# A change to a kernel

A Trainium2 kernel in raw Bass. Each change is traced through the code before it is run; then its result is given, and at the end why.

## The inputs

From the reference program:

~~~python
kernel_name = 'mk_xattn_ffn_d2_seqx_r4_f62e88'
~~~

The reference program's inputs, by name, type and shape:

~~~text
x: float32 [4, 1024, 256]
ctx_768: float32 [4, 64, 192]
mask_BxS2_bk0: bool [4, 64]
L0_xattn_W_q: float32 [256, 512]
L0_xattn_W_k: float32 [192, 512]
L0_xattn_W_v: float32 [192, 512]
L0_xattn_W_o: float32 [512, 256]
L0_xattn_b_o: float32 [256]
L0_ffn_Wr: float32 [256, 8]
L0_ffn_W1: float32 [8, 256, 1024]
L0_ffn_W2: float32 [8, 1024, 256]
L1_xattn_w_q: float32 [256, 1024]
L1_xattn_w_k: float32 [192, 1024]
L1_xattn_w_v: float32 [192, 1024]
L1_xattn_w_o: float32 [1024, 256]
L1_xattn_b_o: float32 [256]
L1_ffn_Wg: float32 [256, 8]
L1_ffn_W11: float32 [8, 256, 512]
L1_ffn_W12: float32 [8, 256, 512]
L1_ffn_W2: float32 [8, 512, 256]
~~~

## The kernel

This version passes the check below. Parts that the changes do not touch are left out, as marked.

~~~python
from contextlib import ExitStack
import numpy as np
import concourse.bass as bass
import concourse.mybir as mybir
from concourse.alu_op_type import AluOpType as ALU
F32 = mybir.dt.float32
F32R = mybir.dt.float32r
BF16 = mybir.dt.bfloat16
I32 = mybir.dt.int32
U8 = mybir.dt.uint8
ACT = mybir.ActivationFunctionType
AX = mybir.AxisListType
P = 128
B, SEQ, D = 4, 1024, 256
TOK = B * SEQ
NT = TOK // P
KC = D // P
KEYS, CTX, DH = 64, 192, 64
CP = CTX // 2
E = 8
EPS = 1e-5
BIG = -3.3895313892515355e38
G = 4
# ... lines 24 to 27 left out
T1 = 256
ROOM = TOK + T1
IDLE_ROW = E * ROOM
D1_ROWS = IDLE_ROW + T1
NT1 = (2 * TOK + E * (T1 - 1)) // T1
META = 4
DW = D + META
def is_int(v):
    return isinstance(v, (int, np.integer))
def wait(eng, sem, value):
    if not is_int(value) or value > 0:
        eng.wait_ge(sem, value)
class Chain:
    def __init__(self, eng, sem, round_, n):
        self.eng, self.sem, self.base, self.n, self.j = eng, sem, round_ * n, n, 0
    def __call__(self, ins):
        self.j += 1
        ins.then_inc(self.sem, 1)
        self.eng.wait_ge(self.sem, self.base + self.j)
    def end(self):
        assert self.j == self.n, (self.j, self.n)
class Steps:
    def __init__(self, eng, sem, start, steps, need=wait):
        self.eng, self.sem, self.start, self.steps, self.need, self.j = eng, sem, start, list(steps), need, 0
    def add_wait(self, sem, value):
        self.steps.insert(0, (sem, value))
    def more(self, n, hold=()):
        while n > 0 and self.steps:
# ... lines 56 to 61 left out
            if self.j:
                self.need(self.eng, self.sem, self.start + self.j)
            s().then_inc(self.sem, 1)
# ... lines 65 to 68 left out
def counted(base):
    def need(eng, sem, value):
        if not is_int(value) or value > 0:
            eng.wait_ge(sem, base.get(sem, 0) + value)
    return need
class Program:
# ... lines 75 to 84 left out
    def sem(self, name):
        return self.nc.alloc_semaphore(name=name)
    def both(self, name):
        if name not in self.shared:
            self.shared[name] = self.sem(name)
# ... lines 90 to 92 left out
def constants(p, ins):
# ... lines 94 to 96 left out
    p.x = p.sb("x", [P, NT, DW])
# ... lines 98 to 104 left out
    p.token = p.sb("token", [P, NT])
    p.iota_i = p.sb("iota_i", [P, NT], I32)
    p.tab = p.sb("tab", [P, 3, NT1], I32)
    p.own = p.sb("own", [P, NT1, 1])
    p.spare = p.sb("spare", [P, T1 // P, 1])
    p.shift = p.sb("shift", [P, T1 // P, 1])
    p.factor0 = p.sb("factor0", [P, NT])
    p.row0 = p.sb("row0", [P, NT], I32)
    p.next = p.sb("next_row", [P, 1, E])
    p.wr = [p.sb(f"wr{layer}", [P, KC, E]) for layer in range(2)]
    p.psum = p.keep.enter_context(p.nc.psum_tensor("psum", [P, 8, 512], F32))
    p.zero = p.at(167, "zero", [P, CAP // P * D])
    p.s_x = [p.sem(f"x_rows_loaded{q}") for q in range(4)]
    p.s_zero, p.s_zeroed = p.sem("zero_memset"), p.sem("zero_fill")
    p.s_const, p.s_sel, p.s_vec, p.s_head = (p.sem(n) for n in ("const_memset", "const_select", "const_vector", "first_head"))
    st = Stage()
    def loads(e):
        for q in range(4):
            t = slice(q * NT // 4, (q + 1) * NT // 4)
            e.dma_start(p.x[:, t, 0:D], ins["x"].rearrange("(t p) d -> p t d", p=P)[:, t, :]).then_inc(p.s_x[q], 16)
        e.wait_ge(p.s_zero, 1)
        for q in range(E):
            e.dma_start(p.d0[q * CAP:(q + 1) * CAP, :].rearrange("(p r) d -> p (r d)", p=P),
                        p.zero[:, :]).then_inc(p.s_zeroed, 16)
            r0, n = E * CAP + q * SEQ // 2, SEQ // 2
            e.dma_start(p.d0[r0:r0 + n, :].rearrange("(p r) d -> p (r d)", p=P),
                        p.zero[:, 0:n // P * D]).then_inc(p.s_zeroed, 16)
        e.dma_start(p.d1[IDLE_ROW:IDLE_ROW + T1, :].rearrange("(p r) d -> p (r d)", p=P),
                    p.zero[:, 0:T1 // P * DW]).then_inc(p.s_zeroed, 16)
        e.dma_start(p.out[TOK:TOK + T1, :].rearrange("(p r) d -> p (r d)", p=P),
                    p.zero[:, 0:T1 // P * D]).then_inc(p.s_zeroed, 16)
    def gpsimd(e):
# ... lines 137 to 144 left out
        e.iota(p.iota_i[:, :], pattern=[[P, NT]], base=0, channel_multiplier=1).then_inc(p.s_sel, 1)
    def vector(e):
        e.memset(p.zero[:, :], 0.0).then_inc(p.s_zero, 1)
# ... lines 148 to 154 left out
    st.loads, st.gpsimd, st.vector = loads, gpsimd, vector
    return st
ZEROED = 16 * (2 * E + 2)
VECTOR = 2 * E + 1
def attention_setup(p, layer, ins, base, before):
# ... lines 160 to 190 left out
    s_w, s_wo, s_zero, s_kv, s_kvc = (p.both(x) for x in ("ctx_wk_loaded", "wo_loaded", "vd_zero", "kv", "kv_copied"))
# ... lines 192 to 195 left out
    if layer == 0:
        s_keep, s_keep_u, s_masked = (p.sem(n + x) for x in ("keep", "mask_loaded", "masked"))
    else:
        s_kvst, s_k, s_v = (p.sem(n + x) for x in ("kv_stored", "k_loaded", "v_loaded"))
    need = counted(base)
# ... lines 201 to 205 left out
    KV_AT = {NT: range(0, 2), NT + 1: range(2, 5)}
# ... lines 207 to 218 left out
    def context_loads(e):
# ... lines 220 to 223 left out
        e.dma_start(ctxT[:, :, :], ins["ctxT"].rearrange("(c p) k -> p c k", p=CP)).then_inc(s_w, 16)
        e.dma_start(wk[:, :, :], ins[f"wk{layer}"].rearrange("(c p) n -> p c n", p=CP)).then_inc(s_w, 16)
# ... lines 226 to 238 left out
    def v_loads(e):
        need(e, s_zero, 1)
# ... lines 241 to 254 left out
    def gpsimd(e):
        if layer == 1:
            e.wait_ge(before.s_up, before.UPS * E)
        e.memset(vd[:, :, :, :], 0.0).then_inc(s_zero, 1)
# ... lines 259 to 262 left out
    def tensor_kv(e, units):
        for j in units:
            if j == 0:
                need(e, s_w, 32)
# ... lines 267 to 293 left out
    def tensor_n(e, b):
        if b == 0:
# ... lines 296 to 300 left out
            need(e, s_mlo, st.MS - 2)
# ... lines 302 to 317 left out
    def vector(e):
# ... lines 319 to 324 left out
        if layer == 0:
            for j in range(2 * PR):
# ... lines 327 to 330 left out
                else:
                    need(e, s_zero, 1)
# ... lines 333 to 358 left out
    st = Stage()
    st.v_loads = v_loads
    st.context_loads, st.loads, st.late_loads, st.gpsimd, st.vector = context_loads, loads, late_loads, gpsimd, vector
    st.tensor_kv, st.scalar_kv, st.kv_store = tensor_kv, scalar_kv, kv_store
    st.s_kvst = s_kvst if layer == 1 else None
    st.KV_AT, st.KV_AFTER = KV_AT, KV_AFTER
    st.tensor_m, st.tensor_n, st.scalar_m, st.scalar_n, st.vector_m, st.vector_n = \
        tensor_m, tensor_n, scalar_m, scalar_n, vector_m, vector_n
    st.m_hi, st.m_lo, st.n_hi, st.n_lo, st.masked = m_hi, m_lo, n_hi, n_lo, masked
    st.s_m, st.s_mlo, st.s_n, st.s_nlo, st.s_wr, st.s_next = s_m, s_mlo, s_n, s_nlo, s_wr, s_next
    st.s_masked = s_masked if layer == 0 else None
    st.MS, st.NS = 2 * PR, B * PR
    st.need = need
    st.done = {s_w: 32, s_wo: 16, s_zero: 1, s_kv: 2 * PR, s_kvc: 2 * PR, s_m: st.MS, s_mhi: st.MS, s_mlo: st.MS,
               s_n: st.NS, s_nhi: st.NS, s_nlo: st.NS, s_wv: 16, s_wq: 16, s_next: E, s_bo: 16, s_wr: 16, s_bohi: 2}
    return st
def attention(p, layer, ins, setup, base, before):
    ps = p.psum
    m_hi, m_lo, n_hi, n_lo, masked, wr = setup.m_hi, setup.m_lo, setup.n_hi, setup.n_lo, setup.masked, p.wr[layer]
    H = 8 if layer == 0 else 16
    CH = 1 if layer == 0 else 2
    RA = 5 if layer == 0 else 12
    NR = 18 if layer == 0 else 24
    PR, W = H // 2, H * KEYS
# ... lines 383 to 389 stand in the diff
    at = lambda kib, name, shape, dt=F32: p.at(kib, n + name, shape, dt)
    place = {"next": 95.25}
    def small(name, shape, dt=F32):
        t = at(place["next"], name, shape, dt)
        place["next"] += -(-int(np.prod(shape[1:])) * mybir.dt.size(dt) // 32) / 32
        assert layer == 1 or place["next"] <= 98
        return t
    xn = at(68, "xn", [P, 2, D])
    xT_hi, xT_lo = (at(k, x, [P, 2, KC, P], F32R) for k, x in ((70 + HALF, "xT_hi"), (72 + HALF, "xT_lo")))
    prob = [at(k, f"prob{j}", [P, W]) for j, k in enumerate((74 + HALF, 76 + HALF if layer == 0 else 164))]
    pT_hi, pT_lo = (at(k, x, [P, PR, P], F32R) for k, x in zip((78 + HALF, 80 + HALF) if layer == 0 else (146 + HALF, 150 + HALF), ("pT_hi", "pT_lo")))
    xfT = at(94.25 if layer == 0 else 154.25, "xfT", [P, KC, P])
    if layer == 1:
        place["next"] = 163
    nmx, sm, rc = (small(x, [P, 2, H, 1]) for x in ("neg_max", "sum", "rcp"))
    stats = small("stats", [P, 2, 2, 6])
    mv = small("mv", [P, 4, 2, 2])
    ve = small("var_eps", [P, 4, 2])
    rs = small("rstd", [P, 4, 2])
    nb2 = small("nb2", [P, 4])
    if layer == 1:
        assert place["next"] <= 164
        place["next"] = 155.25
    lg = small("lg", [P, 2 * G, E])
    sh, sh2, ex, a1, a2, pos = (small(x, [P, G, E]) for x in ("sh", "sh2", "ex", "a1", "a2", "pos"))
    oh, c12 = (small(x, [P, G, CH, E]) for x in ("oh", "c12"))
    oh_b = small("oh_b", [P, G, E], BF16)
    ranks = small("ranks", [P, G + 1, E])
    f1, r1, r2, r3, r4 = (small(x, [P, G, 1]) for x in ("f1", "r1", "r2", "r3", "r4"))
    if layer == 0:
        stage = at(82.25, "stage", [P, RING, D])
        own_row = small("own_row", [P, NT, 1])
    else:
        row1 = small("row1", [P, NT, CH], I32)
        rowf = small("rowf", [P, G, CH])
        num = small("num", [P, NT1, 1])
        num_i = small("num_i", [P, NT1], I32)
        num_t = small("num_t", [P, NT1])
        t_off = small("t_off", [P, E])
        upto = small("upto", [P, E, E])
        room = small("room", [P, E])
        first, ra = (small(x, [P, NT1, 1]) for x in ("first", "ra"))
# ... lines 432 to 439 stand in the diff
    s_got, s_cmb = [S(f"gathered{j}") for j in range(G)], S("combined")
    s_bn1, s_ag1, s_bn2, s_ag2 = S("stats1"), S("mean_var1"), S("stats2"), S("mean_var2")
    s_eps, s_rs, s_nb2 = S("var_eps"), S("rstd"), S("neg_mean2")
    s_xn, s_xT, s_xThi, s_xTlo = S("xn"), S("xT"), S("xT_hi"), S("xT_lo")
    s_sim, s_mx, s_exp, s_rcp, s_p = (S(x) for x in ("scores", "max", "exp", "reciprocal", "prob"))
    s_pT, s_pThi, s_pTlo, s_out, s_res = (S(x) for x in ("pT", "pT_hi", "pT_lo", "output", "residual"))
    s_xf, s_xfT, s_xfTc, s_lgp, s_lg = (S(x) for x in ("xf", "xfT", "xfT_copied", "logits", "logits_copied"))
    s_route, s_rexp, s_pos, s_posr = (S(x) for x in ("routing", "route_exp", "ranks", "ranks_copied"))
    s_scat, s_store = [S(f"scattered{j}") for j in range(RING)], [S(f"x_stored{j}") for j in range(4)]
    s_const = S("own_rows")
    S_BANK, T_BANK, O_BANK, X_BANK = 0, 4, 6, 7
    RANK0 = 256
    LOGITS = slice(RANK0 + (G + 1) * E, RANK0 + (G + 2) * E)
    ok = lambda t: 0 <= t < NT
    flat = lambda ap: ap.rearrange("p a b -> p (a b)")
    iters = range(FIRST, LAST)
    def scores_ps(t):
        return flat(ps[:, S_BANK + (t % 2) * NB:S_BANK + (t % 2 + 1) * NB, :])
    def pT_ps():
        return flat(ps[:, T_BANK:T_BANK + NB, :])
    def cnt(t):
# ... lines 461 to 474 stand in the diff
    def pair(t):
        return 0 if ok(t - 1) else 1, 2 if ok(t + 6) else 1
    def nrs(t):
# ... lines 478 to 500 stand in the diff
    def tensor(e, ahead=None):
        e.wait_ge(p.s_sel, 3)
        for t in iters:
            if ok(t + 8) and t < -4:
                setup.tensor_m(e, t + 8)
            if -4 <= t < 0:
                setup.tensor_n(e, t + 4)
            if t == -3:
                setup.need(e, setup.s_mlo, setup.MS)
                if layer == 0:
                    e.wait_ge(setup.s_masked, B)
            if t == 0:
                setup.need(e, setup.s_nlo, setup.NS)
                setup.need(e, setup.s_wr, 16)
            if ok(t):
                need(e, s_p, t + 1)
                need(e, s_pTlo, t)
                for r in range(PR):
                    mm = e.transpose(ps[:, T_BANK + r // 4, (r % 4) * P:(r % 4 + 1) * P],
                                     prob[t % 2][:, r * P:(r + 1) * P], p.ident[:, :])
                mm.then_inc(s_pT, 1)
            if ok(t + 4) or ok(t - 2):
# ... lines 523 to 536 left out
            if ok(t + 3):
                b = (t + 3) // (NT // B)
# ... lines 539 to 549 left out
                mm.then_inc(s_sim, 1)
# ... lines 551 to 554 left out
            if ok(t):
                b = t // (NT // B)
# ... lines 557 to 571 left out
            if g is not None:
                N = GROUPS[g][1] - GROUPS[g][0]
                need(e, s_route, g * NR + RA)
# ... lines 575 to 582 left out
    def scalar(e, ahead=None):
        for t in iters:
# ... lines 585 to 600 left out
            for g, (a, b) in enumerate(GROUPS):
                if t == rank_iter(g):
                    need(e, s_route, g * NR + 2)
                    e.activation(ex[:, 0:b - a, :], sh[:, 0:b - a, :], ACT.Exp).then_inc(s_rexp, 1)
            if ok(t + 2):
# ... lines 606 to 608 left out
                for h in range(H):
                    last = e.activation(prob[q][:, h * KEYS:(h + 1) * KEYS], scores_ps(t)[:, h * KEYS:(h + 1) * KEYS],
                                        ACT.Exp, bias=nmx[:, q, h, :], accum_out=sm[:, q, h, :])
                last.then_inc(s_exp, 1)
# ... lines 613 to 621 left out
    def gpsimd(e):
        def scatter(u):
            need(e, s_route, routed(u))
            need(e, s_xf, u + 1)
            for c in range(CH):
                dst = p.d0 if layer == 0 else p.d1
                idx = p.row0[:, u:u + 1] if layer == 0 else row1[:, u, c:c + 1]
                src = rows2(u) if layer == 0 else p.x[:, u, :]
                e.indirect_dma_start(dst[:, :], bass.IndirectOffsetOnAxis(ap=idx, axis=0),
# ... lines 631 to 634 left out
        for t in iters:
# ... lines 636 to 640 left out
            if layer == 1 and t == 1:
                setup.need(e, setup.s_n, setup.NS)
                e.iota(num_i[:, :], pattern=[[1, NT1]], base=0, channel_multiplier=0).then_inc(s_num, 1)
            if layer == 1 and ok(t + 8):
                need(e, s_cmb, cnt(t + 4))
                e.indirect_dma_start(got[:, t % G, :], None, p.d0[:, :],
                                     bass.IndirectOffsetOnAxis(ap=p.row0[:, t + 8:t + 9], axis=0)).then_inc(s_got[t % G], 16)
            if layer == 0 and t == LAG:
                e.wait_ge(p.s_zeroed, ZEROED)
            if t < NT - 3:
# ... lines 651 to 664 left out
            if t >= NT - 3:
                for u in scattered_at(t):
                    scatter(u)
    def routing(e, g):
        a, b = GROUPS[g]
# ... lines 670 to 674 left out
        l = lg[:, (g % 2) * G:(g % 2) * G + N, :]
# ... lines 676 to 700 left out
        else:
            w1, w2 = p.x[:, gs, D:D + 1], p.x[:, gs, D + 1:D + 2]
            steps += [lambda: TT(v(a2), v(ex), o2, ALU.mult),
# ... lines 704 to 707 left out
                      lambda: TT(w2, v(r3), w1, ALU.mult)]
# ... lines 709 to 728 left out
        return Steps(e, s_route, g * NR, steps, need)
    def plan_constants(q):
        need(q, s_num, 1)
        q.tensor_copy(num[:, :, 0], num_i[:, :]).then_inc(s_pc, 1)
        need(q, s_pc, 1)
        q.tensor_scalar(num_t[:, :], num[:, :, 0], float(T1), None, ALU.mult).then_inc(s_pc, 1)
        q.tensor_scalar(t_off[:, :], p.expert8[:, 0, :], -float(ROOM), float(T1 - 1), ALU.mult, ALU.add).then_inc(s_pc, 1)
        q.tensor_tensor(upto[:, :, :], p.expert8[:, :, :].to_broadcast([P, E, E]),
                        p.expert8[:, :, :].rearrange("p o e -> p e o").to_broadcast([P, E, E]), ALU.is_le).then_inc(s_pc, 1)
        for r in range(TC):
            q.tensor_scalar(p.spare[:, r, :], p.token[:, r:r + 1], float(TOK), None, ALU.add).then_inc(s_pc, 1)
            q.tensor_scalar(p.shift[:, r, :], p.token[:, r:r + 1], -1.0, float(T1), ALU.mult, ALU.add).then_inc(s_pc, 1)
    def plan(q):
        b0, b1 = ps[:, S_BANK, :], ps[:, S_BANK + 1, :]
        t_a, t_b = b0[:, 0:E].bitcast(I32), b0[:, 8:8 + E].bitcast(I32)
        t_n, t_s, own = b0[:, 16:16 + E], b0[:, 24:24 + E], b0[:, 32:32 + NT1]
        ra_p, f_p = b0[:, 80:80 + NT1], b0[:, 128:128 + NT1]
        prod = b0[:, 192:192 + E * E].rearrange("p (a b) -> p a b", a=E)
        cmp = b1[:, 0:NT1 * E].rearrange("p (a b) -> p a b", a=NT1)
        wide = lambda a: a[:, None, :].to_broadcast([P, NT1, E])
        q.tensor_copy(tail_i[:, :], p.next[:, 0, :]).then_inc(s_tab, 1)
        need(q, s_exp, NT)
        need(q, s_pc, 4 + 2 * TC)
# ... lines 752 to 758 stand in the diff
        c(q.tensor_reduce(own, cmp, AX.X, ALU.add))
        q.tensor_scalar(p.tab[:, 1, :], own, float(E - 1), None, ALU.min)
        q.tensor_scalar(ra_p, own, float(E - 1), None, ALU.min)
        c(q.tensor_scalar(ra[:, :, 0], own, float(E - 1), None, ALU.min))
        q.tensor_tensor(p.tab[:, 2, 2:NT1], ra_p[:, 2:NT1], ra[:, 0:NT1 - 2, 0], ALU.not_equal).then_inc(s_tab, 1)
        c(q.tensor_scalar(room[:, :], t_n, -float(T1), float(ROOM), ALU.mult, ALU.add))
        c(q.tensor_tensor(cmp, cmp, wide(room[:, :]), ALU.mult))
        c(q.tensor_reduce(f_p, cmp, AX.X, ALU.add))
        c(q.tensor_tensor(first[:, :, 0], f_p, num_t[:, :], ALU.add))
        q.tensor_scalar(p.tab[:, 0, :], first[:, :, 0], float(IDLE_ROW), None, ALU.min).then_inc(s_tab, 1)
        c(q.tensor_scalar(p.own[:, :, 0], own, -1.0, float(E), ALU.mult, ALU.add))
        c.end()
    def vector(e):
        e.wait_ge(p.s_vec, VECTOR)
        if layer == 0:
            e.tensor_scalar(own_row[:, :, 0], p.token[:, :], float(E * CAP), None, ALU.add).then_inc(s_const, 1)
        else:
            e.tensor_scalar(p.x[:, :, D + 2], p.token[:, :], -float(TOK + T1), None, ALU.add).then_inc(s_const, 1)
        need(e, s_const, 1)
        setup.need(e, setup.s_next, E)
        todo = []
        per = 3 if layer == 0 else 4
        for t in iters:
# ... lines 782 to 785 left out
            if t == 2 and layer == 1:
                e.memset(zero[:, :], 0.0).then_inc(s_zero, 1)
                plan_constants(e)
            if ok(t + 1):
                q = (t + 1) % 2
                need(e, s_exp, t + 2)
                need(e, s_p, cnt(t - 1))
                e.reciprocal(rc[:, q, :, :], sm[:, q, :, :]).then_inc(s_rcp, 1)
            need(e, s_out, cnt(t - 1))
            need(e, s_lgp, cnt(t - 3))
            g = rank_at(t - 1)
            if g is not None:
                need(e, s_pos, g + 1)
            if ok(t - 1):
                e.tensor_tensor(p.x[:, t - 1, 0:D], ps[:, O_BANK, 0:D], p.x[:, t - 1, 0:D], ALU.add).then_inc(s_res, 1)
            if g is not None:
                N = GROUPS[g][1] - GROUPS[g][0]
                e.tensor_copy(flat(ranks[:, 0:N + 1, :]), ps[:, O_BANK, RANK0:RANK0 + (N + 1) * E]).then_inc(s_posr, 1)
            if ok(t - 3):
                g = [a <= t - 3 < b for a, b in GROUPS].index(True)
                a, b = GROUPS[g]
                e.tensor_copy(lg[:, (g % 2) * G + t - 3 - a, :], ps[:, O_BANK, LOGITS]).then_inc(s_lg, 1)
                if t - 3 == b - 1:
# ... lines 809 to 815 stand in the diff
                    s.more(k, (s_rexp, s_posr) if t < rank_iter(g) else (s_posr,) if t == rank_iter(g) else ())
                    k -= s.j - before
                    if s.j < NR:
                        return
                    todo.pop(0)
            if ok(t + 2):
                need(e, s_sim, t + 3)
                e.tensor_reduce(nmx[:, t % 2, :, 0], scores_ps(t).rearrange("p (h k) -> p h k", h=H), AX.X,
                                ALU.max, negate=True).then_inc(s_mx, 1)
            if ok(t - 1):
                need(e, s_res, t)
                e.bn_stats(stats[:, t % 2, 0, :], p.x[:, t - 1, 0:D]).then_inc(s_bn2, 1)
            if ok(t):
                need(e, s_pThi, t + 1)
                e.tensor_tensor(flat(pT_lo[:, :, :]), pT_ps(), flat(pT_hi[:, :, :]).bitcast(F32),
                                ALU.subtract).then_inc(s_pTlo, 1)
            if ok(t - 1):
                need(e, s_bn2, t)
                e.bn_aggr(mv[:, t % 4, 0, :], stats[:, t % 2, 0, :]).then_inc(s_ag2, 1)
            x6 = p.x[:, t + 6, 0:D] if ok(t + 6) else None
            if ok(t + 6) and layer == 1:
                need(e, s_got[(t + 6) % G], 16 * ((t + 6) // G + 1))
                e.scalar_tensor_tensor(x6, got[:, (t + 6) % G, :], p.factor0[:, t + 6:t + 7], x6,
                                       ALU.mult, ALU.add).then_inc(s_cmb, 1)
            more(per - 2)
            if ok(t + 6) and layer == 0 and (t + 6) % (NT // 4) == 0:
                e.wait_ge(p.s_x[(t + 6) // (NT // 4)], 16)
            if ok(t + 6):
                need(e, s_cmb, t + 7 if layer == 1 else 0)
                e.bn_stats(stats[:, t % 2, 1, :], x6).then_inc(s_bn1, 1)
            more(1)
            if ok(t + 6):
                need(e, s_bn1, t + 7)
                e.bn_aggr(mv[:, t % 4, 1, :], stats[:, t % 2, 1, :]).then_inc(s_ag1, 1)
            more(1)
            if ok(t + 4):
                need(e, s_xThi, t + 5)
                need(e, s_xfTc, cnt(t - 2))
                e.tensor_tensor(flat(xT_lo[:, t % 2, :, :]), ps[:, X_BANK, 0:D],
                                flat(xT_hi[:, t % 2, :, :]).bitcast(F32), ALU.subtract).then_inc(s_xTlo, 1)
            more(2)
            if ok(t + 5):
                i = (t - 1) % 4
                need(e, s_rs, nrs(t - 1))
                need(e, s_xT, cnt(t + 3))
                e.tensor_scalar(xn[:, (t + 1) % 2, :], p.x[:, t + 5, 0:D], mv[:, i, 1, 0:1], rs[:, i, 1:2],
                                ALU.subtract, ALU.mult).then_inc(s_xn, 1)
            more(2)
        assert not todo
        if layer == 1:
# ... lines 866 to 872 stand in the diff
    st.done = {s: NT for s in (s_bn1, s_ag1, s_bn2, s_ag2, s_nb2, s_xn, s_xT, s_xThi, s_xTlo, s_sim, s_mx, s_exp, s_rcp, s_p,
                               s_pT, s_pThi, s_pTlo, s_out, s_res, s_xf, s_xfT, s_xfTc, s_lgp, s_lg)}
    st.done |= {s: nrs(LAST) for s in (s_eps, s_rs)}
    st.done |= {s: len(GROUPS) for s in (s_rexp, s_pos, s_posr)}
    st.done |= {s_scat[r]: 16 * CH * len(range(r, NT, RING)) for r in range(RING)}
    st.done |= {s_route: NR * len(GROUPS), s_const: 1}
    return st
def experts_capacity(p, ins, setup, rows_from):
    ps = p.psum
    FC, TC = F0 // P, CAP // P
    HALVES = ((0, 3), (3, 2))
    n = "E0_"
    at = lambda kib, name, shape, dt=F32: p.at(kib, n + name, shape, dt)
    pair = lambda name, k0, k1, shape: [at(k, f"{name}{j}", shape, F32R) for j, k in enumerate((k0, k1))]
    w1, w2 = at(98, "w1", [P, KC, F0]), at(106, "w2", [P, F0 // P, D])
    w1_hi, w1_lo = pair("w1_hi", 114, 0, [P, KC, F0]), pair("w1_lo", 122, 8, [P, KC, F0])
    w2_hi, w2_lo = pair("w2_hi", 130, 80.5, [P, FC, D]), pair("w2_lo", 138, 88.5, [P, FC, D])
    h_hi, h_lo = (at(k, x, [P, 2, FC, 3 * P], F32R) for k, x in ((16 + HALF, "h_hi"), (40 + HALF, "h_lo")))
    raw = at(64.5, "raw", [P, 2, KC * F1])
    raw_hi, raw_lo = (at(k, x, [P, KC * F1], F32R) for k, x in ((72.5, "raw_hi"), (76.5, "raw_lo")))
    xin = at(146, "xin", [P, TC, D])
    xT_hi, xT_lo = (at(k, x, [P, KC, CAP], F32R) for k, x in ((151 + HALF, "xT_hi"), (156 + HALF, "xT_lo")))
    y = at(162, "y", [P, 2, 3, D])
    S = lambda name: p.sem(n + name)
    s_w1, s_w2, s_x = S("w1_loaded"), S("w2_loaded"), S("x_loaded")
# ... lines 898 to 903 left out
    w2_d = ins["w2"].rearrange("e (m p) d -> p e m d", p=P)
# ... lines 905 to 918 left out
    def load_w2(q, e):
        wait(q, s_w2lo, e)
        q.dma_start(w2[:, :, :], w2_d[:, e, :, :]).then_inc(s_w2, 16)
    def load_x(q, e):
        wait(q, s_xT, TC * e)
        q.dma_start(xin[:, :, :], rows[:, e, :, :]).then_inc(s_x, 16)
# ... lines 925 to 933 left out
    def sync(q, kv_store, late, later):
        setup.need(q, setup.s_nlo, setup.NS)
        load_w1(q, 0)
        load_w2(q, 0)
        rows_from.need(q, rows_from.s_out, NT)
        for j in range(2):
            load_raw(q, 0, j)
        rows_from.rows_landed(q)
        load_x(q, 0)
        kv_store(q)
        load_w1(q, 1)
        load_w2(q, 1)
        for e in range(E):
            if e + 1 < E:
                load_x(q, e + 1)
            else:
                late(q)
            store_raw(q, e, 0)
            if e + 2 < E:
                load_w1(q, e + 2)
            if e + 1 < E:
                load_raw(q, e + 1, 0)
            store_raw(q, e, 1)
            if e == E - 1:
                later(q)
            if e + 2 < E:
                load_w2(q, e + 2)
            if e + 1 < E:
                load_raw(q, e + 1, 1)
            for h, (c0, cn) in enumerate(HALVES):
                q.wait_ge(s_y, TC * e + c0 + cn)
                q.dma_start(rows[:, e, c0:c0 + cn, :], y[:, h, 0:cn, :]).then_inc(s_st[h], 16)
    def transposes(q, e):
        q.wait_ge(s_x, 16 * (e + 1))
        wait(q, s_hlo, 2 * FC * e)
        for c in range(TC):
            for kc in range(KC):
                mm = q.transpose(ps[:, X_BANK + c, kc * P:(kc + 1) * P],
                                 xin[:, c, kc * P:(kc + 1) * P], p.ident[:, :])
            mm.then_inc(s_xT, 1)
    def tensor(q):
# ... lines 975 to 1007 left out
        def body(e, par, last=False):
# ... lines 1009 to 1011 left out
            if not last:
                transposes(q, e + 1)
            down(e, par, 1)
        pairs(q, lambda e, par: body(e, par, is_int(e) and e == E - 1))
    def scalar(q, kv, s_kvst):
        def split_w1(e, par):
            q.wait_ge(s_w1, 16 * (e + 1))
            wait(q, s_dn, TC * (e - 1))
            if is_int(e) and e == 1:
                q.wait_ge(s_kvst, 32)
            q.activation(w1_hi[par][:, :, :], w1[:, :, :], ACT.Copy).then_inc(s_w1hi, 1)
        def split_w2(e, par):
            q.wait_ge(s_w2, 16 * (e + 1))
            q.activation(w2_hi[par][:, :, :], w2[:, :, :], ACT.Copy).then_inc(s_w2hi, 1)
# ... lines 1026 to 1033 left out
        def hidden(e, h, last):
            cn = HALVES[h][1]
            for m in range(FC):
# ... lines 1037 to 1040 left out
                if m == 3 and (h == 0 or last):
# ... lines 1042 to 1051 left out
        def body(e, par, last=False):
            hidden(e, 0, last)
            hidden(e, 1, last)
            if not last:
# ... lines 1056 to 1059 left out
        pairs(q, lambda e, par: body(e, par, is_int(e) and e == E - 1))
    def vector(q):
# ... lines 1062 to 1078 left out
        def outputs(e, par, h):
            c0, cn = HALVES[h]
            wait(q, s_st[h], 16 * e)
            for c in range(cn):
                q.wait_ge(s_dn, TC * e + c0 + c + 1)
                if not is_int(e):
                    q.sem_inc(p.s_land, 1)
                q.tensor_copy(y[:, h, c, :], ps[:, Y_BANK + (c0 + c + par) % 2, 0:D]).then_inc(s_y, 1)
        rows_from.rows_landed(q)
        split_w(0, 0)
        split_x(0)
        def body(e, par, last=False):
            hidden(e, 0)
            hidden(e, 1)
            if not last:
                split_w(e + 1, 1 - par)
            outputs(e, par, 0)
            if not last:
                split_x(e + 1)
            outputs(e, par, 1)
        pairs(q, lambda e, par: body(e, par, is_int(e) and e == E - 1))
    def gpsimd(q):
        def split_w(e, par):
            q.wait_ge(s_w2hi, e + 1)
            q.tensor_tensor(w2_lo[par][:, :, :], w2[:, :, :], w2_hi[par][:, :, :].bitcast(F32),
# ... lines 1104 to 1110 left out
        def body(e, par):
            split_raw(e, 0)
            if not is_int(e) or e < E - 1:
# ... lines 1114 to 1116 left out
    st = Stage()
    st.sync, st.tensor, st.scalar, st.gpsimd, st.vector = sync, tensor, scalar, gpsimd, vector
    st.s_w1lo, st.s_w2lo, st.s_up, st.s_y, st.s_st = s_w1lo, s_w2lo, s_up, s_y, s_st
    st.s_rlo, st.s_sthi, st.s_stlo = s_rlo, s_sthi, s_stlo
    st.UPS, st.YS = 2 * FC, TC * E
    return st
def experts_top2(p, ins, rows_from):
    ps = p.psum
    FC, TC = F1 // P, T1 // P
# ... lines 1126 to 1128 left out
    up_w = at(0, "up_w", [P, 2, 2, 2, KC, F1], F32R)
    w2 = at(32, "w2", [P, 2, FC, D])
    w2_hi, w2_lo = (at(k, x, [P, 2, FC, D], F32R) for k, x in ((40, "w2_hi"), (48, "w2_lo")))
    xT_hi, xT_lo = (at(k, x, [P, KC, T1], F32R) for k, x in ((56 + HALF, "xT_hi"), (58 + HALF, "xT_lo")))
    xin = at(82, "xin", [P, 2, TC, DW])
    sg, hf = (at(k, x, [P, FC, T1]) for k, x in ((87, "sg"), (91, "hf")))
    h_hi, h_lo = (at(k, x, [P, 2, FC, T1], F32R) for k, x in ((95 + HALF, "h_hi"), (103 + HALF, "h_lo")))
    y = at(111.5, "y", [P, 2, TC, D])
    wt, dest = at(116, "wt", [P, 2, TC, 1]), at(116.25, "dest", [P, 2, TC, 1], I32)
    ma, mb = (at(k, x, [P, TC, 1]) for k, x in ((116.5, "ma"), (116.75, "mb")))
    S = lambda name: p.sem(n + name)
    s_w, s_w2, s_x = ([S(f"{x}_loaded{j}") for j in range(2)] for x in ("w1", "w2", "x"))
    s_xT, s_xThi, s_xTlo, s_w2hi, s_w2lo = S("xT"), S("xT_hi"), S("xT_lo"), S("w2_hi"), S("w2_lo")
    s_up, s_sg, s_hf, s_hhi, s_hlo, s_dn, s_y = (S(x) for x in ("up", "silu", "h", "h_hi", "h_lo", "down", "y_scaled"))
    s_mt, s_add = S("meta_steps"), S("rows_added")
    UP_BANK, X_BANK, Y_BANK = 0, 4, 6
    d1 = p.d1
    up_d = p.up1.rearrange("e p j w n -> e p (j w n)")
    w2_d = ins["w22"].rearrange("e (m p) d -> p e m d", p=P)
    def nth(i):
        return (i + 2) // 2 if is_int(i) else (i + 2) >> 1
    def tiles_loop(eng, body):
        body(0, 0, False)
        body(1, 1, False)
        with eng.Fori(1, NT1 // 2) as j:
            body(2 * j, 0, False)
            body(2 * j + 1, 1, False)
        body(NT1 - 1, 0, True)
    assert NT1 % 2 == 1
# ... lines 1158 to 1163 stand in the diff
        def changed(i):
            return q.value_load(p.tab[0:1, 2, i:i + 1] if is_int(i) else p.tab[0:1, 2, bass.ds(i, 1)], min_val=0, max_val=1)
        def load_up(i, par):
            e = expert(i)
            new = None if is_int(i) and i < 2 else changed(i)
            wait(q, s_up, FC * (i - 1))
            land(q, i)
            q.dma_start(up_w[:, par, :, :, :, :].rearrange("p j w c f -> p (j w c f)").bitcast(F32),
                        up_d[e, :, :], cond=new).then_inc(s_w[par], 16)
        def load_w2(i, par):
            e = expert(i)
            new = None if is_int(i) and i < 2 else changed(i)
            wait(q, s_w2lo, i - 1)
            land(q, i)
            q.dma_start(w2[:, par, :, :], w2_d[:, e, :, :], cond=new).then_inc(s_w2[par], 16)
        def load_x(i, par):
            r = q.value_load(p.tab[0:1, 0, i:i + 1] if is_int(i) else p.tab[0:1, 0, bass.ds(i, 1)], min_val=0, max_val=IDLE_ROW)
            wait(q, s_mt, NM * (i - 1))
            wait(q, s_xT, i - 1)
# ... lines 1183 to 1197 stand in the diff
        tiles_loop(q, body)
    def tensor(q):
        def transposes(i, par):
            q.wait_ge(s_x[par], 16 * nth(i))
            wait(q, s_xTlo, i)
            for c in range(TC):
                for kc in range(KC):
                    mm = q.transpose(ps[:, X_BANK + kc, c * P:(c + 1) * P],
                                     xin[:, par, c, kc * P:(kc + 1) * P], p.ident[:, :])
            mm.then_inc(s_xT, 1)
        def down(i, par):
            wait(q, s_w2lo, i + 1)
            wait(q, s_hlo, (i + 1) * FC)
            for c in range(TC):
                wait(q, s_y, TC * i + c - 1)
                k = 0
                for m in range(FC):
                    for a, w in ((h_hi, w2_hi), (h_lo, w2_hi), (h_hi, w2_lo)):
                        mm = q.matmul(ps[:, Y_BANK + c, 0:D], a[:, par, m, c * P:(c + 1) * P], w[:, par, m, :],
                                      start=(k == 0), stop=(k == 3 * FC - 1))
                        k += 1
                mm.then_inc(s_dn, 1)
        def body(i, par, last):
            q.wait_ge(s_xTlo, i + 1)
            q.wait_ge(s_w[par], 16 * nth(i))
            for m in range(FC):
                wait(q, s_hf, i * FC + m - 3)
                for half in range(2):
                    bank = ps[:, UP_BANK + m, half * T1:(half + 1) * T1]
                    k = 0
                    for c in range(KC):
                        for w, x in ((0, xT_hi), (0, xT_lo), (1, xT_hi)):
                            mm = q.matmul(bank, up_w[:, par, half, w, c, m * P:(m + 1) * P], x[:, c, :],
# ... lines 1231 to 1233 left out
            if not last:
                transposes(i + 1, 1 - par)
            if not is_int(i) or i > 0:
                down(i - 1, 1 - par)
            if last:
                down(i, par)
        rows_from.need(q, rows_from.s_lg, NT)
        rows_from.need(q, rows_from.s_posr, rows_from.GROUPS)
        transposes(0, 0)
        tiles_loop(q, body)
    def scalar(q):
        def split_w2(i, par):
            q.wait_ge(s_w2[par], 16 * nth(i))
            wait(q, s_dn, TC * (i - 1))
            q.activation(w2_hi[:, par, :, :], w2[:, par, :, :], ACT.Copy).then_inc(s_w2hi, 1)
        def split_x(i, par):
            q.wait_ge(s_xT, i + 1)
            q.activation(xT_hi[:, :, :], ps[:, X_BANK:X_BANK + KC, 0:T1], ACT.Copy).then_inc(s_xThi, 1)
# ... lines 1252 to 1256 left out
        def body(i, par, last):
            for m in range(FC):
                q.wait_ge(s_up, i * FC + m + 1)
                wait(q, s_hf, (i - 1) * FC + m + 1)
                q.activation(sg[:, m, :], ps[:, UP_BANK + m, 0:T1], ACT.Silu).then_inc(s_sg, 1)
# ... lines 1262 to 1265 left out
            if not last:
# ... lines 1267 to 1271 left out
    def vector(q):
# ... lines 1273 to 1276 left out
        def split_w2(i, par):
            q.wait_ge(s_w2hi, i + 1)
            q.tensor_tensor(w2_lo[:, par, :, :], w2[:, par, :, :], w2_hi[:, par, :, :].bitcast(F32),
                            ALU.subtract).then_inc(s_w2lo, 1)
        def split_x(i, par):
            q.wait_ge(s_xThi, i + 1)
            q.tensor_tensor(xT_lo[:, :, :], ps[:, X_BANK:X_BANK + KC, 0:T1], xT_hi[:, :, :].bitcast(F32),
                            ALU.subtract).then_inc(s_xTlo, 1)
        def meta(i, par):
            m = lambda j: xin[:, par, :, D + j:D + j + 1]
            own_i = p.own[:, i:i + 1, 0] if is_int(i) else p.own[:, bass.ds(i, 1), 0]
            TT, STT = q.tensor_tensor, q.scalar_tensor_tensor
            return Steps(q, s_mt, i * NM, [
                (s_x[par], 16 * nth(i)),
                lambda: TT(ma[:, :, :], m(0), m(1), ALU.subtract),
                lambda: STT(ma[:, :, 0], xin[:, par, :, D + 3], own_i, ma[:, :, 0], ALU.is_equal, ALU.mult),
                lambda: TT(wt[:, par, :, :], ma[:, :, :], m(1), ALU.add),
                lambda: STT(mb[:, :, 0], xin[:, par, :, D + 2], 0.0, p.shift[:, :, 0], ALU.is_lt, ALU.mult),
# ... lines 1295 to 1302 left out
        def body(i, par, last):
            small = meta(i, par)
            for m in range(FC):
                q.wait_ge(s_sg, i * FC + m + 1)
                wait(q, s_hlo, (i - 1) * FC + m + 1)
                q.tensor_tensor(hf[:, m, :], ps[:, UP_BANK + m, T1:2 * T1], sg[:, m, :],
# ... lines 1309 to 1314 left out
            if not last:
# ... lines 1316 to 1320 left out
            if not is_int(i) or i > 0:
                outputs(i - 1, 1 - par)
            wait(q, s_mt, NM * (i + 1))
            wait(q, s_add, 16 * TC * (i - 1))
            q.tensor_copy(dest[:, par, :, :], mb[:, :, :])
            if last:
                outputs(i, par)
        split_x(0, 0)
        tiles_loop(q, body)
    def gpsimd(q):
        def add(i, par):
            wait(q, s_add, 16 * TC * i)
            for c in range(TC):
                wait(q, s_y, TC * i + c + 1)
                land(q, i)
                q.indirect_dma_start(p.out[:, :], bass.IndirectOffsetOnAxis(ap=dest[:, par, c, :], axis=0),
                                     y[:, par, c, :], None, compute_op=ALU.add).then_inc(s_add, 16)
        def body(i, par, last):
            if not is_int(i) or i > 0:
                add(i - 1, 1 - par)
            if last:
                add(i, par)
        rows_from.x_stored(q)
# ... lines 1344 to 1349 stand in the diff
    p = Program(nc)
    p.out = out
    p.d0 = nc.dram_tensor("rows0", [D0_ROWS, D], F32, kind="Internal").ap()
    p.d1 = nc.dram_tensor("rows1", [D1_ROWS, DW], F32, kind="Internal").ap()
    p.kv1 = nc.dram_tensor("kv1", [2, P, 8 * B * KEYS], F32, kind="Internal").ap()
    p.up1 = nc.dram_tensor("up1", [E, P, 2, 2, KC * F1], F32, kind="Internal").ap()
    p.s_land = p.sem("landing")
    first = constants(p, ins)
    setup0 = attention_setup(p, 0, ins, {}, None)
    att0 = attention(p, 0, ins, setup0, {}, None)
    exp0 = experts_capacity(p, ins, setup0, att0)
    setup1 = attention_setup(p, 1, ins, setup0.done, exp0)
    att1 = attention(p, 1, ins, setup1, att0.done, exp0)
    exp1 = experts_top2(p, ins, att1)
    with nc.Block() as block:
        @block.sync
        def _(e):
            setup0.context_loads(e)
            setup0.loads(e)
            setup0.late_loads(e)
            first.loads(e)
# ... lines 1371 to 1378 stand in the diff
            setup0.tensor_kv(e, range(8))
            att0.tensor(e, setup1)
            setup1.tensor_kv(e, setup1.KV_AFTER)
            exp0.tensor(e)
            att1.tensor(e)
            exp1.tensor(e)
        @block.scalar
        def _(e):
# ... lines 1387 to 1393 stand in the diff
            first.vector(e)
            setup0.vector(e)
            att0.vector(e)
            exp0.vector(e)
            setup1.vector(e)
            att1.vector(e)
            exp1.vector(e)
        @block.gpsimd
        def _(e):
            first.gpsimd(e)
            setup0.gpsimd(e)
            att0.gpsimd(e)
            exp0.gpsimd(e)
            setup1.gpsimd(e)
            att1.gpsimd(e)
            exp1.gpsimd(e)
    p.keep.close()
def kernel(x, ctx_768, mask_BxS2_bk0, L0_xattn_W_q, L0_xattn_W_k, L0_xattn_W_v, L0_xattn_W_o, L0_xattn_b_o,
           L0_ffn_Wr, L0_ffn_W1, L0_ffn_W2, L1_xattn_w_q, L1_xattn_w_k, L1_xattn_w_v, L1_xattn_w_o,
           L1_xattn_b_o, L1_ffn_Wg, L1_ffn_W11, L1_ffn_W12, L1_ffn_W2):
    import concourse.bacc as bacc
    from concourse.bass_utils import run_bass_kernel_spmd as run
    a = lambda v: np.ascontiguousarray(np.asarray(v))
    arrays = {
# ... lines 1418 to 1422 left out
        "wr0": a(L0_ffn_Wr), "w1": a(L0_ffn_W1), "w2": a(L0_ffn_W2),
# ... lines 1424 to 1428 left out
    ins = {name: nc.dram_tensor("in_" + name, v.shape, mybir.dt.from_np(v.dtype), kind="ExternalInput").ap()
           for name, v in arrays.items()}
    out = nc.dram_tensor("out", (TOK + T1, D), F32, kind="ExternalOutput").ap()
# ... lines 1432 to 1434 left out
~~~

## The check

Each version is built for the chip and then run in the instruction-level simulator with its race detector on. The run must end, and the outputs must be finite and agree with the reference within bounds. A version can fail by a data race, a semaphore race, a deadlock, NaN or inf, wrong values, a read of memory that it has not written, or a refusal by the build. The simulator fills memory that was never written with NaN and refuses most reads of bytes that still belong to an earlier tile. The race detector takes semaphore waits and drains, with what follows from them, as order. Queue order serves between TensorE's matmuls and transposes, except in the row-tile case below; on another engine it does not order a compute instruction's write after an earlier compute instruction's read, whatever the distance. It also counts as data races, when nothing orders them, two engines on one PSUM bank and 32-partition quadrant, reads included; two matmuls from different row tiles of one tiling mode into one bank and quadrant; and two Pool instructions in which different Q7 cores both read or both write the same 16 partitions, the cores being counted from each operand's start partition. A wait on an engine's compute instruction covers its earlier compute instructions. Most reads of SBUF or PSUM bytes last written under another tensor's name are refused, padding included.

## Change 1, to the kernel above

~~~diff
--- before.py
+++ after.py
@@ -383,7 +383,7 @@
     NB = W // 512
     TC = T1 // P
     n = f"L{layer}_"
-    GROUPS = [(a, a + G) for a in range(0, NT - G, G)] + [(NT - 4, NT - 2), (NT - 2, NT)]
+    GROUPS = [(a, a + G) for a in range(0, NT - 4 - 4 * layer, G)] + [(a, a + 2) for a in range(NT - 4 - 4 * layer, NT, 2)]
     FIRST, LAST = -8, NT + 5
     LAG = 10 if layer == 0 else 9
     RING = 12
@@ -432,8 +432,8 @@
         tail_i = small("tail_i", [P, E], I32)
         assert place["next"] <= 160
         zero = at(160, "zero", [P, TC * DW])
-        s_num, s_pc, s_tb, s_tab, s_tail, s_zero = (p.sem(n + x) for x in ("number", "plan_constants", "table_steps", "table",
-                                                                           "tails_zeroed", "zero"))
+        s_num, s_pc, s_tb, s_tab, s_tail0, s_tail, s_zero = (
+            p.sem(n + x) for x in ("number", "plan_constants", "table_steps", "table", "tail0_zeroed", "tails_zeroed", "zero"))
         got = at(64, "got", [P, G, D])
     S = p.both
     need = counted(base)
@@ -461,14 +461,15 @@
         return max(0, min(t + 1, NT))
     def rank_iter(g):
         a, b = GROUPS[g]
-        return b + 3 if b - a == G else b + 2
+        return b + 3 if b <= NT - 4 else b + 2
     def rank_at(t):
         for g in range(len(GROUPS)):
             if t == rank_iter(g):
                 return g
         return None
     def scattered_at(t):
-        late = {NT - 2: (20, 21), NT - 1: (22, 23), NT + 1: (24, 25, 26, 27), NT + 2: (28, 29), NT + 4: (30, 31)}
+        late = {NT - 2: (20, 21), NT - 1: (22, 23), NT + 1: (24, 25, 26, 27), NT + 2: (28, 29), NT + 4: (30, 31)} if layer == 0 \
+            else {NT - 3: (20, 21), NT - 2: (22, 23), NT - 1: (24, 25), NT + 1: (26, 27), NT + 2: (28, 29), NT + 4: (30, 31)}
         return late[t] if t in late else [u for u in range(20) if t == u + LAG]
     def routed(u):
         return NR * (1 + [a <= u < b for a, b in GROUPS].index(True))
@@ -478,23 +479,25 @@
         return sum(1 for v in range(FIRST, t + 1) if ok(v - 1) or ok(v + 6))
     def rows2(u):
         return stage[:, u % RING, :] if layer == 0 else p.x[:, u, 0:D]
-    def sync(e):
+    def sync(e, first_weights=None):
         if layer == 1:
             out_t = p.out[0:TOK, :].rearrange("(t p) d -> p t d", p=P)
             for t in range(NT):
                 need(e, s_res, t + 1)
                 e.dma_start(out_t[:, t, :], p.x[:, t, 0:D]).then_inc(s_store[t % 4], 16)
+                if t == NT - 3:
+                    first_weights(e)
     def tails(e, experts):
         need(e, s_zero, 1)
         need(e, s_tab, 1)
         for j in experts:
             r = e.value_load(tail_i[0:1, j:j + 1], min_val=0, max_val=IDLE_ROW - T1)
-            e.dma_start(p.d1[bass.ds(r, T1), :].rearrange("(p c) d -> p (c d)", p=P), zero[:, :]).then_inc(s_tail, 16)
+            e.dma_start(p.d1[bass.ds(r, T1), :].rearrange("(p c) d -> p (c d)", p=P), zero[:, :]).then_inc(s_tail if j else s_tail0, 16)
     def rows_landed(e):
         for r in range(RING):
             need(e, s_scat[r], 16 * CH * len(range(r, NT, RING)))
-        if layer == 1:
-            need(e, s_tail, 16 * E)
+    def tails_landed(e):
+        need(e, s_tail, 16 * (E - 1))
     def x_stored(e):
         for j in range(4):
             need(e, s_store[j], 16 * NT // 4)
@@ -752,7 +755,8 @@
         c = Chain(q, s_tb, 0, 13)
         c(q.tensor_tensor(t_a, p.next[:, 0, :], t_off[:, :], ALU.add))
         c(q.tensor_scalar(t_b, t_a, 8, None, ALU.arith_shift_right))
-        c(q.tensor_copy(t_n, t_b))
+        q.tensor_copy(b0[:, 17:16 + E], b0[:, 9:8 + E].bitcast(I32))
+        c(q.tensor_scalar(b0[:, 16:17], b0[:, 8:9].bitcast(I32), 1.0, None, ALU.max))
         c(q.tensor_tensor(prod, t_n[:, None, :].to_broadcast([P, E, E]), upto[:, :, :], ALU.mult))
         c(q.tensor_reduce(t_s, prod, AX.X, ALU.add))
         c(q.tensor_tensor(cmp, num[:, :, :].to_broadcast([P, NT1, E]), wide(t_s), ALU.is_ge))
@@ -809,7 +813,7 @@
                     todo.append((g, routing(e, g)))
                     todo[-1][1].add_wait(s_lg, b)
             def more(k):
-                k = 2 * NR if t >= NT else k
+                k = 2 * NR if t >= NT else 2 * k if t >= NT - 4 and layer == 1 else k
                 while todo and k > 0:
                     g, s = todo[0]
                     before = s.j
@@ -866,7 +870,8 @@
             plan(e)
     st = Stage()
     st.sync, st.tensor, st.scalar, st.gpsimd, st.vector = sync, tensor, scalar, gpsimd, vector
-    st.tails, st.rows_landed, st.x_stored, st.need = tails, rows_landed, x_stored, need
+    st.tails, st.rows_landed, st.tails_landed, st.x_stored, st.need = tails, rows_landed, tails_landed, x_stored, need
+    st.s_tail0 = s_tail0 if layer == 1 else None
     st.s_out, st.s_sim, st.s_lg, st.s_posr, st.s_xfTc = s_out, s_sim, s_lg, s_posr, s_xfTc
     st.s_tab = s_tab if layer == 1 else None
     st.GROUPS = len(GROUPS)
@@ -1158,6 +1163,10 @@
     def land(eng, i):
         if not is_int(i):
             eng.sem_inc(p.s_land, 1)
+    def first_weights(q):
+        rows_from.need(q, rows_from.s_sim, NT)
+        q.dma_start(up_w[:, 0, :, :, :, :].rearrange("p j w c f -> p (j w c f)").bitcast(F32), up_d[0, :, :]).then_inc(s_w[0], 16)
+        q.dma_start(w2[:, 0, :, :], w2_d[:, 0, :, :]).then_inc(s_w2[0], 16)
     def sync(q):
         def expert(i):
             return q.value_load(p.tab[0:1, 1, i:i + 1] if is_int(i) else p.tab[0:1, 1, bass.ds(i, 1)], min_val=0, max_val=E - 1)
@@ -1183,15 +1192,17 @@
             land(q, i)
             q.dma_start(xin[:, par, :, :],
                         d1[bass.ds(r, T1), :].rearrange("(c p) d -> p c d", p=P)).then_inc(s_x[par], 16)
+        rows_from.rows_landed(q)
+        q.wait_ge(rows_from.s_tail0, 16)
+        q.dma_start(xin[:, 0, :, :], d1[0:T1, :].rearrange("(c p) d -> p c d", p=P)).then_inc(s_x[0], 16)
         q.wait_ge(rows_from.s_tab, 2)
-        rows_from.need(q, rows_from.s_sim, NT)
-        load_up(0, 0)
-        load_w2(0, 0)
-        rows_from.rows_landed(q)
+        load_up(1, 1)
+        load_w2(1, 1)
+        rows_from.tails_landed(q)
         q.wait_ge(rows_from.s_tab, 3)
-        load_x(0, 0)
+        load_x(1, 1)
         def body(i, par, last):
-            if not last:
+            if not last and not (is_int(i) and i == 0):
                 load_up(i + 1, 1 - par)
                 load_x(i + 1, 1 - par)
                 load_w2(i + 1, 1 - par)
@@ -1344,6 +1355,7 @@
         tiles_loop(q, body)
         q.wait_ge(s_add, 16 * TC * NT1)
     st = Stage()
+    st.first_weights = first_weights
     st.sync, st.tensor, st.scalar, st.gpsimd, st.vector = sync, tensor, scalar, gpsimd, vector
     return st
 def build(nc, ins, out):
@@ -1371,8 +1383,8 @@
             setup1.context_loads(e)
             exp0.sync(e, setup1.kv_store, setup1.loads, setup1.v_loads)
             setup1.late_loads(e)
-            att1.sync(e)
-            att1.tails(e, range(3, E))
+            att1.sync(e, exp1.first_weights)
+            att1.tails(e, range(5, E))
             exp1.sync(e)
         @block.tensor
         def _(e):
@@ -1387,7 +1399,7 @@
             att0.scalar(e, setup1)
             exp0.scalar(e, lambda q: setup1.scalar_kv(q, setup1.KV_AFTER), setup1.s_kvst)
             att1.scalar(e)
-            att1.tails(e, range(0, 3))
+            att1.tails(e, range(0, 5))
             exp1.scalar(e)
         @block.vector
         def _(e):
~~~

### Trace

1. Hunks in order.
- GROUPS splits layer 1's last eight tiles in pairs.
- Semaphore `s_tail0` is added.
- `rank_iter` tests `b <= NT - 4`.
- `scattered_at` gets a layer 1 table.
- `att1.sync` calls `first_weights` at t = 29.
- `tails` sends expert 0 to `s_tail0`; `tails_landed` is split from `rows_landed`.
- `plan` forces `t_n[0]` to at least 1, in PSUM bank 0.
- `more` doubles k for t >= 28 in layer 1.
- `experts_top2` gets `first_weights` (up_w half 0, w2 half 0), a fixed first load of xin, and preloads for tile 1.
- The tails split becomes 0..4 on scalar and 5..7 on sync.

2. GROUPS with NT = 32. Layer 0: range(0, 28, 4) gives seven groups, then (28,30) and (30,32), the same nine as before. Layer 1: six groups of four up to 24, then (24,26), (26,28), (28,30), (30,32), ten in all. Layer 0's `rank_iter` values keep b+3 up to b = 28, then 32 and 34. Layer 1 gets 27, 29, 31, 32, 34 at the end. `st.GROUPS` and `st.done` use `len(GROUPS)`, and layer 1 counts from att0.done, so the totals agree.

3. Are the routing steps issued in time? NR = 24, RA = 12, and normally 2+1+1+2+2 = 8 steps per trip.
- Group 5 is appended at t = 26, has at most 16 steps by the end of t = 27, and its last 8 fit the first three calls of t = 28 (4+2+2).
- Group 6 is appended at t = 28 and gets 4+4 there. At t = 29 up to 16 more run until the `s_posr` hold. The tensor rank matmul of t = 29 needs step 12, which is issued by then unless an earlier hold stops it; only `(s_posr,)` holds at `rank_iter`. Vector then meets `need(e, s_pos, g + 1)` at t = 30, and group 6 ends in that trip.
- Group 7 starts at t = 30 with what is left of the 16, at least 4 if 12 remained in group 6, and gets up to 16 more at t = 31. Step 12 is reached before the t = 32 wait.
- Groups 8 and 9 run at 48 steps per call, as the pairs did before.
The exact positions of the two holds are in left-out lines.

4. Could doubling make vector wait on `s_rexp` before issuing something scalar needs in the same trip? For t >= 28, ok(t+4), ok(t+5) and ok(t+6) are all false. No vector instruction therefore lies between the `more` calls, and the doubled calls delay nothing in that trip. Scalar's exp needs only `g * NR + 2` from the routing.

5. Slots of `lg`. Tile 26 (group 7, slot 1) is copied at t = 29, and group 5 ended at t = 28. Tile 28 (group 8, slot 0) is copied at t = 31, and group 6 ended at t = 30. Tile 30 (group 9, slot 1) comes at t = 33, and group 7 ended at t = 32. The early reads of lg are covered by `self.need(self.eng, self.sem, self.start + self.j)` in later steps of the same group. `ranks` is rewritten at t = 30, 32, 33 and 35, each time after the preceding group ended.

6. Scatters of layer 1. Tiles 0..19 go at u+9, so 19 goes at t = 28; then 29: 20,21; 30: 22,23; 31: 24,25; 33: 26,27; 34: 28,29; 36: 30,31. All 32 go once, and LAST = 37 includes 36. Tiles 24,25 at t = 31 wait for group 6, ended by vector at t = 30. Tiles 26,27 wait for group 7, ended at 32. Group 8 ends at 33 and group 9 at 35. Each scatter waits on an earlier vector trip, so the printed lines form no cycle. The totals in `rows_landed` are per ring slot and unchanged.

7. Sync at t = 29. It has passed `need(e, s_res, 30)`, then waits for `s_sim` NT. Tensor issues scores for t+3 = 31 at trip 28, so the wait closes without tile 30's store. No cycle follows, even if a later xf waits for a store.

8. Does the early DMA overwrite live bytes? up_w half 0 is 0..16 KiB (the whole is 32 KiB, w2 starting at 32), and w2 half 0 is 32..36. Previously `s_tab` 2 also stood in front. The placement of m_hi, m_lo, n_hi and n_lo is left out. Layer 1's printed tensors sit at 64..78 + HALF and from 146 up, leaving 0..64 and about 78..146 for them. The score operands are finished at `s_sim` NT. Had the output operands been in 0..36, outputs of tiles 30 and 31 could race; no printed line shows that, and the passing code named `s_sim` for just these loads.

9. up1 is written by layer 0's experts. Is its landing ordered before this earlier read? The explicit wait is not printed. But layer 1's xT_lo and prob0 overlap raw_hi (72.5..76.5) and raw_lo (76.5..80.5), the split copies of the raw weights; reusing those bytes requires the stores to have been waited for, and `s_sim` NT follows from such writes. w2_d is an input.

10. Plan. The copy covers 17:24 from 9:16, and `b0[:, 16:17]` takes max(b0[:, 8:9], 1). Both are VectorE with one 4-byte PSUM input and a 4-byte PSUM output, which the Trainium skill's PSUM page allows. t_b is waited by the preceding `c(...)`; outputs are disjoint. The wait of the second covers the first, and the chain still counts 13.
Tile count: NT1 = (8192 + 2040)//256 = 39. With expert 0 empty the others need at most (8192 + 1785)//256 = 38, plus 1 makes 39, so it fits.

11. Tile 0 is now always expert 0, first row 0: own = 0 makes f_p = 0 and num_t = 0. The fixed `d1[0:T1, :]`, `up_d[0]` and `w2_d[:, 0]` agree with the table. `changed(2)` compares with the expert of tile 0, which is indeed 0. Rows 0..255 are scattered rows plus tail 0, which covers n0..n0+255; both are waited by `rows_landed(q)` and `q.wait_ge(rows_from.s_tail0, 16)`. Tails 1..7 lie at row ROOM or above.

12. Counts. `s_tail` gets 7 × 16 from the two queues and only the full total is awaited, in keeping with the DMA page's warning about partial values. s_w[0], s_w2[0] and s_x[0] get their first 16 once; s_w[1], s_w2[1] and s_x[1] come from the preloads, and body(0) skips its loads. Body(1) loads tile 2. `load_up(1, 1)` stands after `s_tab` 2 and `load_x(1, 1)` after `s_tab` 3 and `tails_landed`, so tab and d1 are written. Tails on scalar and sync wait only on vector.

13. xin may now land while plan still uses banks 0 and 1. The first transposes go to banks 4 and 5. The up matmuls into bank 0 wait `s_xTlo` 1, and vector issues `split_x(0, 0)` only after plan's last chained wait. xin at 82 overlaps nothing live: the scatter of tile 31 and `s_tab` 1 follow all outputs.

14. No fault was found. The riskiest access is the early DMA to up_w half 0, closed by `rows_from.need(q, rows_from.s_sim, NT)` so far as the printed placement shows. The remaining doubt is a race there from an unseen placement, then a stall over unseen holds. The forecast is a pass.

Verdict before the run: it passes the check (chance of passing: 82 in 100).

### Result

The version passed the check. It also gave the right result on a Trainium2 chip.

## Why change 1 passed

A near version failed with a data race:

~~~text
RaceCondition: Single-core race (core 0)
WRITE(psum) without proper synchronization with prior op WRITE(psum) which is DVE instruction #1517, but this WRITE is only synchronized with DVE instructions through #1516.
Prior Instruction I-12486 : DVE TensorCopy wait:S[L1_table_steps]>=2 out=[dt.float32@psum_set+16:[[4096, 128], [1, 8]]] in=[dt.int32@psum_set+8:[[4096, 128], [1, 8]]] 
[cut]
~~~

From that version to this one:

~~~diff
--- before.py
+++ after.py
@@ -756,6 +756,6 @@
         c(q.tensor_tensor(t_a, p.next[:, 0, :], t_off[:, :], ALU.add))
         c(q.tensor_scalar(t_b, t_a, 8, None, ALU.arith_shift_right))
-        q.tensor_copy(t_n, t_b)
-        c(q.tensor_scalar(t_n[:, 0:1], t_b[:, 0:1], 1.0, None, ALU.max))
+        q.tensor_copy(b0[:, 17:16 + E], b0[:, 9:8 + E].bitcast(I32))
+        c(q.tensor_scalar(b0[:, 16:17], b0[:, 8:9].bitcast(I32), 1.0, None, ALU.max))
         c(q.tensor_tensor(prod, t_n[:, None, :].to_broadcast([P, E, E]), upto[:, :, :], ALU.mult))
         c(q.tensor_reduce(t_s, prod, AX.X, ALU.add))
~~~

The riskiest spot is the new pair of writes into `t_n` in `plan`. The copy carries no increment and no wait follows it; only the next instruction goes through `c(...)`. That is sound only if neither of the two instructions writes bytes that the other touches.

Here `q.tensor_copy(b0[:, 17:16 + E], ...)` fills columns 17 to 23, while `c(q.tensor_scalar(b0[:, 16:17], ..., ALU.max))` fills column 16. Both read `t_b`, which the preceding `c(...)` has already waited for. The chain's wait after the second also covers the first, by the check's rule that a wait on an engine's compute instruction covers its earlier compute instructions, before `prod` reads all eight columns.

The near version copied all of `t_n` and then rewrote `t_n[:, 0:1]` with no wait between. Its message names the TensorCopy with output `psum_set+16`, eight columns, as DVE #1517, and says that the later PSUM write is synchronized only through #1516. The later instruction is cut off, but in the printed chain only the `ALU.max` writes those bytes before a wait that covers the copy.

The deciding rule comes from the check and the message: queue order on VectorE does not order two overlapping writes. Making the outputs disjoint removes the overlap without adding a step, so `Chain(q, s_tb, 0, 13)` still counts 13.

The trace in hindsight. The forecast was right. Step 10 decided it: it noted that the preceding `c(...)` has waited for `t_b`, that the "outputs are disjoint", that the second's wait covers the first, and that the chain counts 13. It did not rank this pair as the riskiest access, although the near version failed just there; step 14 chose the early load of `up_w` instead. Step 8 rested on the unprinted placement of the layer 1 operands, step 9 on an inferred wait for the stores into `up1`, step 3 on left-out hold lines, and part of step 13 on what lies at 82 KiB. The simulator pass settles those doubts for the checker; the run on the chip gave right values.

To carry over. When one VectorE write is split in two so that one element is treated apart, check that the two outputs share no bytes or that a wait stands between them, and that the later one's wait comes before the first read of both.
